# A change to a kernel

A Trainium2 kernel in raw Bass. Each change is traced through the code before it is run; then its result is given, and at the end why.

## The inputs

From the reference program:

~~~python
kernel_name = 'mk_adaln_attn_ffn_d1_seqx_r4_b85a25'
~~~

The reference program's inputs, by name, type and shape:

~~~text
x: float32 [64, 64, 512]
itok_B_1_198: int32 [64]
itok_B_0_6: int32 [64]
L0_cond_weights: float32 [200, 64, 64]
L0_attn_Wq: float32 [512, 512]
L0_attn_bq: float32 [512]
L0_attn_Wk: float32 [512, 256]
L0_attn_bk: float32 [256]
L0_attn_Wv: float32 [512, 256]
L0_attn_bv: float32 [256]
L0_attn_Wo: float32 [512, 512]
L0_attn_bo: float32 [512]
L0_attn_Wr: float32 [512, 16]
L0_attn_br: float32 [16]
L0_cond2_W: float32 [512, 512]
L0_cond2_A: float32 [8, 16, 512]
L0_cond2_Bm: float32 [8, 512, 16]
L0_cond2_scalings: float32 [8]
L0_ffn_gate_W_packed: int32 [4096, 256]
L0_ffn_gate_scales: float32 [4096, 16]
L0_ffn_up_W_packed: int32 [4096, 256]
L0_ffn_up_scales: float32 [4096, 16]
L0_ffn_down_W_packed: int32 [512, 2048]
L0_ffn_down_scales: float32 [512, 128]
~~~

## The kernel

This version passes the check below. Parts that the changes do not touch are left out, as marked.

~~~python
from contextlib import ExitStack
import numpy as np
import concourse.bass as bass
from concourse import mybir
F32 = mybir.dt.float32
F32R = mybir.dt.float32r
I32 = mybir.dt.int32
U32 = mybir.dt.uint32
BF16 = mybir.dt.bfloat16
ALU = mybir.AluOpType
ACT = mybir.ActivationFunctionType
AX_X = mybir.AxisListType.X
# ... lines 13 to 16 left out
TOK = 256
# ... lines 18 to 22 left out
HI, LO = 0, 1
THREE = [(HI, HI), (HI, LO), (LO, HI)]
def build(nc, a, out):
    B, C, D = a["x"].shape
    NCP = a["gate_packed"].shape[0]
# ... lines 28 to 30 left out
    NT = B // NB
# ... lines 32 to 36 left out
    TOPK = C // 2
    MIXES = 4
    assert D == HALF and C == 64 and KC == 4 and NF == 4 and NE == 4 and NCP == 16 and NT == NE * NF
    ATT_SCALE = HD ** -0.5
    h_scr = nc.dram_tensor("h_scratch", (NF, P, NM, 2, 2, HALF), F32, kind="Internal").ap()
    w_scr = nc.dram_tensor("w_scratch", (NCP, 2, P, NM, 2, 256), F32, kind="Internal").ap()
    d_scr = nc.dram_tensor("d_scratch", (NCP, P, 2, 2, 2, 256), F32, kind="Internal").ap()
# ... lines 44 to 49 left out
    with ExitStack() as ctx:
        def sem(name):
            return ctx.enter_context(nc.semaphore(name))
        def sb_in(stack):
            return lambda name, shape, dt: stack.enter_context(nc.sbuf_tensor(name, shape, dt))
        def ps_in(stack):
            return lambda name, shape, dt: stack.enter_context(nc.psum_tensor(name, shape, dt))
        sb = sb_in(ctx)
        packed = sb("packed", [P, 3, 256], I32)
        scales = sb("scales", [P, 3, 256], F32)
        magnitude = sb("magnitude", [P, 2, 256], I32)
        signed_scale = sb("signed_scale", [P, 2, 256], I32)
        lut_line = sb("lut_line", [P, 2, 256], F32)
        lut_v = sb("lut_v", [P, 3, 2, 256], F32)
        w_parts = sb("w_parts", [P, 2, 2, 2, 256], F32R)
        with ExitStack() as token_stage:
            sb = sb_in(token_stage)
            ps = ps_in(token_stage)
            wq = sb("wq", [P, 2, KC, 512], F32R)
            wk = sb("wk", [P, 2, KC, 256], F32R)
            wv = sb("wv", [P, 2, KC, 256], F32R)
            k_diagonal = sb("k_diagonal", [P, 2, NB, 2, 4, C], F32R)
            x_in = sb("x_in", [P, 2, NP, D], F32)
            wo = sb("wo", [P, 2, KC, 512], F32R)
            with ExitStack() as staging:
                w_stage = sb_in(staging)("w_stage", [P, 2, KC, 512], F32)
                wa_stage = sb_in(staging)("wa_stage", [P, KC, P], F32)
                wb_stage = sb_in(staging)("wb_stage", [P, D], F32)
# ... lines 78 to 83 stand in the diff
            q_parts = sb("q_parts", [P, 2, 2, NB, 2, C], F32R)
            w2 = sb("w2", [P, 2, KC, 512], F32R)
            wr = sb("wr", [P, 2, KC, HEADS], F32R)
            wa = sb("wa", [P, 2, KC, P], F32R)
            wb = sb("wb", [P, 2, 512], F32R)
            bq = sb("bq", [P, 4], F32)
            bk = sb("bk", [P, 2], F32)
            bv = sb("bv", [P, 256], F32)
            bo = sb("bo", [P, 512], F32)
            br = sb("br", [HEADS, 1], F32)
            cos = sb("cos", [P, C], F32)
            sin = sb("sin", [P, C], F32)
            identity = sb("identity", [P, P], F32)
            batch_rows = sb("batch_rows", [2 * NB, NB, P], BF16)
            columns = sb("columns", [P, 2], F32)
            adapter_of = sb("adapter_of", [P, B], I32)
            adapter_scale = sb("adapter_scale", [P, 1], F32)
            adapter_mask = sb("adapter_mask", [P, B], F32)
            cond_of = sb("cond_of", [P, B // 2], I32)
            cond_row = sb("cond_row", [P, B // 2], U32)
            mix = sb("mix", [P, MIXES, NP, C], F32)
            mix_tile = sb("mix_tile", [P, 2, NP, 2, C], F32)
            x1 = sb("x1", [P, NP, D], F32)
            z_rows = sb("z_rows", [NB * HEADS, C], F32)
            rank = sb("rank", [NB * HEADS, C], F32)
            top8 = sb("top8", [NB * HEADS, 8], F32)
            key_bias = sb("key_bias", [NB * HEADS, C], BF16)
            bias_rows = sb("bias_rows", [2 * NB, KV_HEADS * C], BF16)
            rope_in = sb("rope_in", [P, 2, 2, TOK], F32)
            rope_sin = sb("rope_sin", [P, 2, TOK], F32)
            v_sb = sb("v_sb", [P, NP, KV_HEADS, HD], F32)
            row_max = sb("row_max", [P, NP, 2, KV_HEADS], F32)
            row_sum = sb("row_sum", [P, NP, 2, KV_HEADS], F32)
            row_inv = sb("row_inv", [P, NP, 2, KV_HEADS], F32)
            xa = sb("xa", [P, TOK], F32)
            z_sb = xa[0:HEADS, :]
            k_whole = sb("k_whole", [P, 2, TOK], F32R)
            xa_parts = sb("xa_parts", [P, 2, TOK], F32R)
            h_mats = sb("h_mats", [P, 2, NM + 1, P], F32)
            h_out = sb("h_out", [P, NM, 2, P], F32R)
            proj = [ps(f"proj{i}", [P, 512], F32) for i in range(3)]
            scores = [ps(f"scores{q}", [P, 2, KV_HEADS, C], F32) for q in range(NP)]
            pT = [bank[:].rearrange("p b (h e) c -> p (b h) (e c)", e=2) for bank in scores]
            pv = ps("pv", [P, 2, 2, 2, C], F32)
            turn = pv[:].rearrange("p g r b c -> p g (r b c)").rearrange("p g (s n) -> p (g s) n", n=P)
        with ExitStack() as ffn_stage:
            sb = sb_in(ffn_stage)
            ps = ps_in(ffn_stage)
            gu_slot = [sb(f"gu_slot{j}", [P, NM, 2, 256], F32R) for j in range(2)]
            h_ahead = [sb("h_ahead0", [P, AHEAD_MATS, 2, 2, HALF], F32R)]
            h_once = sb("h_once", [P, NM - AHEAD_MATS, 2, 2, HALF], F32R)
            acc = sb("acc", [P, 2, NE, D], F32)
            d_slot = [sb(f"d_slot{j}", [P, 2, 2, D], F32R) for j in range(2)]
            copy_p1 = sb("copy_p1", [P, HALF], F32)
            copy_p6 = sb("copy_p6", [P, HALF], F32)
            copy_p5 = sb("copy_p5", [P, HALF], F32)
            gate = sb("gate", [P, 2, HALF], F32)
            up = sb("up", [P, 2, HALF], F32)
            inter_parts = sb("inter_parts", [P, 2, 2, 2, HALF], F32R)
            h_ahead.append(sb("h_ahead1", [P, AHEAD_MATS, 2, 2, HALF], F32R))
            down = [ps(f"down{i}", [P, D], F32) for i in range(4)]
            bank_a = [ps(f"bank_a{i}", [P, HALF], F32) for i in range(2)]
            bank_b = ps("bank_b", [P, HALF], F32)
            bank_c = ps("bank_c", [P, HALF], F32)
        index_ld = sem("index_ld")
        const_ld = sem("const_ld")
        const_made = sem("const_made")
        cond_row_ready = sem("cond_row_ready")
        mix_ld = [sem(f"mix_ld{n}") for n in range(MIXES)]
        raw_ld = [sem(f"raw_ld{n}") for n in range(4)]
        raw_hi, raw_lo = sem("raw_hi"), sem("raw_lo")
# ... lines 155 to 163 left out
        k_cleared, k_hi, k_lo, k_ready = sem("k_cleared"), sem("k_hi"), sem("k_lo"), sem("k_ready")
# ... lines 165 to 204 left out
        AHEAD, BEHIND = "ahead", "behind"
        def uses_before(it, name):
            bank = BANK[name]
            def count(names):
                return sum(BANK[x] == bank for x in names)
            if isinstance(it, str) and it == AHEAD:
                return count(HEAD[:HEAD.index(name)])
            before = USES[:USES.index(name)]
            if isinstance(it, int) and it == 0:
                return count(HEAD) + count([x for x in before if x not in TAIL])
            start = count(HEAD) - count(TAIL)
            if isinstance(it, str) and it == BEHIND:
                return start + (NT - 1) * count(USES) + count(TAIL) + count(BODY) + count(TAIL[:TAIL.index(name)])
            if isinstance(it, int) and it == NT - 1:
                return start + it * count(USES) + count([x for x in before if x not in HEAD])
            return start + it * count(USES) + count(before)
        def full_wait(eng, it, name):
            eng.wait_ge(proj_full[BANK[name]], uses_before(it, name) + 1)
            return proj[BANK[name]]
        def evacuated(eng, it, name):
            eng.wait_ge(proj_free[BANK[name]], uses_before(it, name) + 1 + PRIMED)
        RAW = [("wr", wr, HEADS, 0), ("wk", wk, 256, 1), ("wa", wa, P, 2), ("wb", wb, None, 3),
               ("wq", wq, 512, 0), ("wv", wv, 256, 1), ("wo", wo, 512, 0), ("w2", w2, 512, 1)]
        SPLIT = {name: j + 1 for j, (name, *_) in enumerate(RAW)}
        N_CONST = 11
        stages = [w_stage[:, 0], w_stage[:, 1], wa_stage, wb_stage]
        def stage_uses(j):
            return [i for i in range(j) if RAW[i][3] == RAW[j][3]]
        def raw_views(j):
            _, parts, cols, n = RAW[j]
            if cols is None:
# ... lines 236 to 248 stand in the diff
        FIRST = [m == 0 or STEPS[m - 1][0] != STEPS[m][0] for m in range(NB2)]
        LAST = [m == NB2 - 1 or STEPS[m + 1][0] != STEPS[m][0] for m in range(NB2)]
        NU = 2 * NB2
        FIRST_HALF, SECOND_HALF = 0, 1
        def mat(v, h):
            return h_ahead[v % 2][:, h] if h < AHEAD_MATS else h_once[:, h - AHEAD_MATS]
        GATE_ROW, UP_ROW, THIRD_ROW = range(3)
        ROW = [THIRD_ROW, THIRD_ROW, GATE_ROW, UP_ROW, GATE_ROW, UP_ROW]
        DQ = 8
        WSTEP = [0, 3, 6, 9, 20, 23]
        WSTEPS = 34
        def packed_count(c, k):
            if k in (0, 1):
                return c * 80 + 32
            if k in (3, 4):
                return c * 80 + 80
            return c * 96 + (48 if k == 2 else 96)
        block = ctx.enter_context(nc.Block())
        @block.sync
        def _(sp):
            sp.sem_inc(x1_stored, PRIMED)
            def passed():
                sp.sem_inc(sp_passed, 1)
            sp.dma_start(cond_of[0:C, :], a["cond_index"][0:1, :].to_broadcast([C, B // 2])).then_inc(index_ld, 16)
            sp.dma_start(cond_of[C:P, :], a["cond_index"][1:2, :].to_broadcast([C, B // 2])).then_inc(index_ld, 16)
            sp.dma_start(columns[:], a["columns"]).then_inc(index_ld, 16)
# ... lines 275 to 282 left out
            for dst, src in ((bq, a["bq"]), (bk, a["bk"]), (cos, a["cos"]), (sin, a["sin"]),
                             (identity, a["identity"]), (batch_rows_f, a["batch_rows"]), (br, a["br"])):
                sp.dma_start(dst[:], src).then_inc(const_ld, 16)
# ... lines 286 to 344 left out
            def load_mat(v, h):
                sp.dma_start(mat(v, h).bitcast(F32), h_scr[VISITS[v][0], :, h]).then_inc(h_ld[h], 16)
            def load_acc(v, q):
                sp.dma_start(acc[:, q], out_tiles[VISITS[v][0], :, q]).then_inc(acc_ld[q], 16)
            def store_acc(v, q):
                sp.dma_start(out_tiles[VISITS[v][0], :, q], acc[:, q]).then_inc(acc_stored[q], 16)
            route(AHEAD, 0)
# ... lines 352 to 380 left out
            for n in range(1, NU):
                m, j = divmod(n, 2)
# ... lines 383 to 406 left out
                lead = since - (3 if len(VISITS[v][1]) > 3 else 2)
# ... lines 408 to 420 left out
        def _(pool):
# ... lines 422 to 448 left out
            def split_store(c, n, step, src, parts, dst, order="p n u h -> p n u h"):
# ... lines 450 to 455 left out
                pool.tensor_copy(parts[:, :, HI, :], src).then_inc(w_step, 1)
                pool.wait_ge(w_step, step + 1)
                pool.tensor_tensor(parts[:, :, LO, :], src, parts[:, :, HI, :].bitcast(F32), ALU.subtract).then_inc(w_step, 1)
# ... lines 459 to 464 left out
            def scale_unit(c, k, last=False):
                row = ROW[k]
                s0 = c * WSTEPS + WSTEP[k]
                pool.wait_ge(dq_step, c * 6 * DQ + (k + 1) * DQ)
                pool.tensor_tensor(lut_v[:, row], lut_v[:, row], signed_scale[:].bitcast(F32), ALU.mult).then_inc(w_step, 1)
                if k < 3:
                    load_packed(c, k + 3)
                elif not last:
                    load_packed(c + 1, k - 3)
            def store_unit(c, k):
                row = ROW[k]
                s0 = c * WSTEPS + WSTEP[k]
                if k < 2:
                    split_store(c, k, s0 + 1, lut_v[:, row], w_parts[:, k],
                                d_scr[c].rearrange("p n u k h -> p (n u) k h")[:, :, k], "p n u h -> p (n u) h")
                    return
                chunk = k // 2 - 1
                n0 = 2 + 4 * chunk
                if k % 2 == 0:
                    split_store(c, n0, s0 + 1, lut_v[:, GATE_ROW], w_parts[:, 0], w_scr[c, chunk, :, W_A11:W_A12 + 1])
                    return
                a11, a12 = lut_v[:, GATE_ROW, 0], lut_v[:, GATE_ROW, 1]
                a21, a22 = lut_v[:, UP_ROW, 0], lut_v[:, UP_ROW, 1]
                s1, s2 = lut_v[:, THIRD_ROW, 0], lut_v[:, THIRD_ROW, 1]
                combine(s0 + 1, s1, a21, a22, ALU.add)
                combine(s0 + 2, s2, s1, a11, ALU.subtract)
                split_store(c, n0 + 1, s0 + 3, lut_v[:, THIRD_ROW], w_parts[:, 1], w_scr[c, chunk, :, W_S1:W_S2 + 1])
                combine(s0 + 5, a21, a11, a21, ALU.subtract)
                split_store(c, n0 + 2, s0 + 6, lut_v[:, UP_ROW], w_parts[:, 0], w_scr[c, chunk, :, W_S3:W_A22 + 1])
                combine(s0 + 8, a12, a12, s2, ALU.subtract)
                split_store(c, n0 + 3, s0 + 9, lut_v[:, GATE_ROW, 1:2], w_parts[:, 1, 0:1], w_scr[c, chunk, :, W_S4:W_S4 + 1])
            def spread(it, t, c):
                s0 = (t * 2 + c) * 4
                m = h_mats[:, c]
# ... lines 499 to 502 left out
                pool.tensor_tensor(m[:, H_T1], m[:, H_B12], m[:, H_B11], ALU.subtract).then_inc(h_combined, 1)
                pool.tensor_tensor(m[:, H_T3], m[:, H_B22], m[:, H_B12], ALU.subtract).then_inc(h_combined, 1)
                pool.wait_ge(h_combined, s0 + 1)
                pool.tensor_tensor(m[:, H_T2], m[:, H_B22], m[:, H_T1], ALU.subtract).then_inc(h_combined, 1)
                pool.wait_ge(h_combined, s0 + 3)
                pool.tensor_tensor(m[:, H_T4], m[:, H_B21], m[:, H_T2], ALU.subtract).then_inc(h_combined, 1)
            def iteration(t):
                pool.wait_ge(x1_stored, t * 16 + PRIMED)
                passed()
                pool.wait_ge(turn_used, t * NP + PRIMED)
                passed()
                for q in range(NP):
                    ins = pool.tensor_tensor(x1[:, q, :], x_in[:, t % 2, q, :], bo[:], ALU.add)
                ins.then_inc(residual_ready, 1)
                if t > 0:
                    store_unit(*UNITS[t - 1][-1])
                if t + MIXES < NT:
                    gather(t + MIXES)
                if t > 0:
                    spread(t, t - 1, 0)
                for unit in UNITS[t][:-1]:
                    scale_unit(*unit)
                    store_unit(*unit)
                if t > 0:
                    spread(t, t - 1, 1)
                scale_unit(*UNITS[t][-1])
            pool.wait_ge(const_ld, N_CONST * 16)
            pool.wait_ge(x_ld[0], 16)
            gather(2)
            gather(3)
            load_packed(0, 1)
            load_packed(0, 2)
            for t in range(NT):
                iteration(t)
# ... lines 537 to 542 stand in the diff
                    store_unit(c, k)
            for k in range(6):
                scale_unit(NCP - 1, k, last=True)
                store_unit(NCP - 1, k)
            for q in w_stored:
                pool.wait_ge(q, NCP * 80)
        @block.tensor
        def _(pe):
            def passed():
                pe.sem_inc(pe_passed, 1)
            def ready(it, name):
                pe.wait_ge(proj_free[BANK[name]], uses_before(it, name) + PRIMED)
                return proj[BANK[name]], proj_full[BANK[name]]
            def products(out_ap, pairs, start=True, stop=True):
                for n, (lhsT, rhs) in enumerate(pairs):
                    ins = pe.matmul(out_ap, lhsT, rhs, start=(start and n == 0), stop=(stop and n == len(pairs) - 1))
                return ins
            def mixing(it, t, tt, par):
                pe.wait_ge(x_ld[par], (tt + 1) * 16)
                pe.wait_ge(mix_ready, t * 2 + 2)
                for name, pair in PAIRS.items():
                    bank, done = ready(it, name)
                    for n, c in enumerate(pair):
                        for q in range(NP):
                            ins = pe.matmul(bank[:, n * TOK + q * P:n * TOK + (q + 1) * P], x_in[:, par, q, c * P:(c + 1) * P],
                                            mix_tile[:, par, q].rearrange("p b c -> p (b c)"), start=True, stop=True)
                    ins.then_inc(done, 1)
# ... lines 570 to 595 left out
            def turn_probs(t, q):
                pe.wait_ge(probs_ready, t * NP + q + 1)
                for g in range(KV_HEADS):
                    ins = pe.transpose(pT[q][:, g, :], probs[:, q, g].rearrange("p b c -> p (b c)"), identity[:])
# ... lines 600 to 686 left out
            mixing(AHEAD, 0, 0, 0)
            pe.wait_ge(const_made, 1)
            pe.wait_ge(raw_lo, SPLIT["wr"])
            routing(AHEAD)
            pe.wait_ge(raw_lo, SPLIT["wk"])
            for name in ("k0", "k1"):
                project(AHEAD, name, wk)
            pe.wait_ge(raw_lo, SPLIT["wq"])
            for name in ("q0", "q1", "q2", "q3"):
                project(AHEAD, name, wq)
# ... lines 697 to 730 left out
            def ffn_unit(n):
                m, j = divmod(n, 2)
# ... lines 733 to 756 left out
                pe.wait_ge(up_added[SECOND_HALF], n + 1)
                product(n, bank_b, W_A22, H_T4, start=False).then_inc(p4_full, 1)
            for name in ("h2", "h3"):
                evacuated(pe, BEHIND, name)
            for n in range(NU):
                ffn_unit(n)
            for k in range(8):
                down_chunk(NB2 - 1, k)
        @block.scalar
        def _(act):
            def split(j):
                stage, hi, lo = raw_views(j)
                act.wait_ge(raw_ld[RAW[j][3]], (len(stage_uses(j)) + 1) * 16)
                act.activation(hi, stage, ACT.Copy).then_inc(raw_hi, 1)
            def mix_diagonal(t, par):
                act.wait_ge(mix_ld[t % MIXES], (t // MIXES + 1) * NP * 16)
                for b in range(2):
                    rows = slice(b * C, (b + 1) * C)
                    act.activation(mix_tile[rows, par, :, b, :], mix[rows, t % MIXES, :, :], ACT.Copy).then_inc(mix_ready, 1)
            def mixed(it):
                for name, (c, _) in PAIRS.items():
                    bank = full_wait(act, it, name)
                    act.activation(hs[:, HI, c:c + 2, :].rearrange("p k n -> p (k n)"), bank[:], ACT.Copy).then_inc(hs_hi, 1)
            def logits(it):
                bank = full_wait(act, it, "z")
                act.activation(z_sb, bank[0:HEADS, 0:TOK], ACT.Identity, bias=br[:, 0:1]).then_inc(proj_free[BANK["z"]], 1)
            def rope_bias(it, t, c):
# ... lines 784 to 790 stand in the diff
                act.wait_ge(rope_done, t * 3 + 1)
                act.activation(k_whole[:], rope_in[:, 0], ACT.Copy).then_inc(k_hi, 1)
            def k_place(t, part, heads):
                if part == HI:
                    act.wait_ge(k_hi, t + 1)
# ... lines 796 to 802 stand in the diff
            def q_high(t, gc):
                act.wait_ge(rope_done, t * 3 + gc + 2)
                act.activation(q_parts[:, HI, gc].rearrange("p b r c -> p r b c"), rope_in[:, 1 - gc].rearrange("p r (b c) -> p r b c", c=C),
                               ACT.Copy).then_inc(q_hi, 1)
            def exp(t, q):
                act.wait_ge(scores_used, t * NP + q + 1)
                act.activation(probs[:, q], probs[:, q], ACT.Exp, scale=ATT_SCALE).then_inc(exp_done, 1)
            def probs_turned(t, q):
                act.wait_ge(pT_full, t * NP + q + 1)
                act.activation(probsT[:], pT[q], ACT.Copy).then_inc(pT_used, 1)
            def heads_high(t, q):
                act.wait_ge(pv_full, t * NP + q + 1)
                act.activation(attnT[:, HI].rearrange("p k n -> p (k n)"), pv[:].rearrange("p g r b c -> p (g r b c)"), ACT.Copy).then_inc(pv_hi, 1)
            def rows_high(t, q):
                act.wait_ge(turn_full, t * NP + q + 1)
                act.activation(x1T[:, HI, :, q * P:(q + 1) * P], turn[:], ACT.Copy).then_inc(turn_hi, 1)
            def ranks(it):
                evacuated(act, it, "xa")
                act.activation(xa_parts[:, HI, :], xa[:], ACT.Copy).then_inc(xa_hi, 1)
            def hidden(it, t, n):
                bank = full_wait(act, it, f"h{n}")
                if t > 0:
                    act.wait_ge(h_lo, (t - 1) * 2 + n // 2 + 1)
                m = h_mats[:, n // 2]
                dst = m[:, H_B11:H_B12 + 1:H_B12 - H_B11, :] if n % 2 == 0 else m[:, H_B21:H_B22 + 1:H_B22 - H_B21, :]
                act.activation(dst, bank[:, 0:TOK].rearrange("p (q c) -> p q c", q=NP), ACT.Copy).then_inc(proj_free[BANK[f"h{n}"]], 1)
            def hidden_high(t, c):
# ... lines 830 to 832 left out
                elif t > 0:
                    act.wait_ge(h_stored[1], t * 16)
                act.activation(h_out[:, :, HI, :], h_mats[:, c, 0:NM, :], ACT.Copy).then_inc(h_hi, 1)
            def iteration(t, par, do_tail=True, do_head=True):
# ... lines 837 to 864 left out
                if do_head:
                    k_place(t + 1, HI, range(4))
                heads_high(t, 1)
                if do_head:
                    k_place(t + 1, LO, (0, 1))
                    rope_bias(it, t + 1, 2)
                    k_place(t + 1, LO, (2,))
                    rope_bias(it, t + 1, 3)
                    k_place(t + 1, LO, (3,))
                    for n in (4, 5):
                        rope_bias(it, t + 1, n)
                rows_high(t, 0)
                if do_head:
                    q_high(t + 1, 0)
                if do_tail:
                    hidden_high(t - 1, 1)
                if do_head:
                    q_high(t + 1, 1)
            split(0)
            split(1)
            act.wait_ge(mix_cleared, 1)
            mix_diagonal(0, 0)
            split(2)
            split(3)
            mixed(AHEAD)
            act.wait_ge(const_ld, N_CONST * 16)
            split(4)
            logits(AHEAD)
            rope_bias(AHEAD, 0, 0)
            rope_bias(AHEAD, 0, 1)
            split(5)
            act.wait_ge(k_cleared, 1)
# ... lines 897 to 909 stand in the diff
                iteration(t, t % 2)
            iteration(NT - 1, 1, do_head=False)
            rows_high(NT - 1, 1)
            ranks(BEHIND)
            for n in range(KC):
                hidden(BEHIND, NT - 1, n)
            def copy_product(n, full, copy, copied, readers):
                act.wait_ge(full, n + 1)
                if n >= 1:
                    act.wait_ge(readers, n)
                act.activation(copy[:], bank_a[n % 2][:], ACT.Copy).then_inc(copied, 1)
            def gelu_first(n):
                act.wait_ge(gate_added[FIRST_HALF], n + 1)
                act.activation(gate[:, FIRST_HALF], gate[:, FIRST_HALF], ACT.Gelu_apprx_tanh).then_inc(gelu_done[FIRST_HALF], 1)
            def gelu_second(n):
                act.wait_ge(p3_full, n + 1)
                if n >= 1:
                    act.wait_ge(inter_done[SECOND_HALF], n)
                act.activation(gate[:, SECOND_HALF], bank_a[n % 2][:], ACT.Gelu_apprx_tanh).then_inc(gelu_done[SECOND_HALF], 1)
            def inter_high(n, q):
                m, j = divmod(n, 2)
                act.wait_ge(inter_done[q], n + 1)
                if m >= 1:
                    act.wait_ge(down_full, 8 * (m - 1) + (4 if q == SECOND_HALF else 8))
                act.activation(inter_parts[:, j, HI, q], up[:, q], ACT.Copy).then_inc(inter_hi[q], 1)
            for n in range(NU):
# ... lines 936 to 939 left out
                elif n == 1:
                    hidden_high(NT - 1, 1)
                elif n % 2 == 0:
# ... lines 943 to 951 left out
        def _(dve):
# ... lines 953 to 959 left out
            def dequantise(c, k, first, last):
# ... lines 961 to 963 left out
                for o in range(first, last):
# ... lines 965 to 969 left out
                    elif o == 1:
                        dve.tensor_scalar(magnitude[:, 1], packed[:, b, :], 4, 7, ALU.logical_shift_right, ALU.bitwise_and).then_inc(dq_step, 1)
                    elif o == 2:
                        if k > 0:
                            dve.wait_ge(w_step, c * WSTEPS + WSTEP[k - 1] + 1)
                        elif not start:
                            dve.wait_ge(w_step, c * WSTEPS - WSTEPS + WSTEP[5] + 1)
                        dve.tensor_scalar(signed_scale[:, 0], packed[:, b, :], 28, -2 ** 31, ALU.logical_shift_left, ALU.bitwise_and).then_inc(dq_step, 1)
                    elif o == 3:
                        dve.tensor_scalar(signed_scale[:, 1], packed[:, b, :], 24, -2 ** 31, ALU.logical_shift_left, ALU.bitwise_and).then_inc(dq_step, 1)
                    elif o == 4:
                        dve.wait_ge(dq_step, base + 2)
                        dve.tensor_scalar(lut_line[:], magnitude[:], 2.0, -8.0, ALU.mult, ALU.add).then_inc(dq_step, 1)
                    elif o == 5:
# ... lines 984 to 986 left out
                    elif o == 6:
                        dve.wait_ge(dq_step, base + 5)
                        dve.scalar_tensor_tensor(lut_line[:], magnitude[:], -2.0, lut_line[:], ALU.add, ALU.max).then_inc(dq_step, 1)
                    else:
# ... lines 991 to 993 left out
                        elif k == 1:
                            dve.wait_ge(w_step, c * WSTEPS + WSTEP[1])
                        elif k >= 4:
                            dve.wait_ge(w_step, c * WSTEPS + WSTEP[4])
                        dve.scalar_tensor_tensor(lut_v[:, ROW[k]], magnitude[:], 0.5, lut_line[:], ALU.mult, ALU.max).then_inc(dq_step, 1)
            def split(j):
                stage, hi, lo = raw_views(j)
                dve.wait_ge(raw_hi, j + 1)
                dve.tensor_tensor(lo, stage, hi.bitcast(F32), ALU.subtract).then_inc(raw_lo, 1)
            def mixed(t):
                for name, (c, _) in PAIRS.items():
                    dve.wait_ge(hs_hi, t * 2 + c // 2 + 1)
                    hi, lo = (hs[:, u, c:c + 2, :].rearrange("p k n -> p (k n)") for u in (HI, LO))
                    dve.tensor_tensor(lo, proj[BANK[name]][:], hi.bitcast(F32), ALU.subtract).then_inc(proj_free[BANK[name]], 1)
            def rope(it, t, n):
                values = rope_in[:, n % 2]
                def by_position(buf):
                    return buf.rearrange("p k (b c) -> p (k b) c", c=C)
                s0 = (t * 3 + n) * 3
                if not (isinstance(t, int) and t == 0 and n == 0):
                    dve.wait_ge(rope_done, t * 3 + n)
                    passed()
                for c in (2 * n, 2 * n + 1):
                    evacuated(dve, it, ROPE[c])
                    passed()
                dve.stream_shuffle(rope_sin[:], values, [(i + HD // 2) % HD for i in range(HD)]).then_inc(rope_step, 1)
                dve.wait_ge(rope_step, s0 + 1)
                dve.tensor_tensor(by_position(values), by_position(values), cos[:].unsqueeze(1).to_broadcast([P, 2 * NB, C]), ALU.mult).then_inc(rope_step, 1)
# ... lines 1022 to 1030 stand in the diff
                                  q_parts[:, HI, gc].rearrange("p b r c -> p r b c").bitcast(F32), ALU.subtract).then_inc(q_ready[gc], 1)
            RANK_STEPS = 2 * TOPK // 8 + 1
            def bound_ranks(t):
                dve.wait_ge(z_ld, (t + 1) * 16)
                dve.tensor_scalar(rank[:], z_rows[:], SIGMOID_ONE, SIGMOID_ZERO, ALU.min, ALU.max).then_inc(topk_step, 1)
            def find_eight(t, r):
                dve.wait_ge(topk_step, t * RANK_STEPS + 2 * r + 1)
                passed()
                dve.max(top8[:], rank[:]).then_inc(topk_step, 1)
            def strike_eight(t, r):
                dve.wait_ge(topk_step, t * RANK_STEPS + 2 * r + 2)
                passed()
                dve.match_replace(rank[:], top8[:], rank[:], PICKED).then_inc(topk_step, 1)
            def keys_masked(t):
                dve.wait_ge(topk_step, (t + 1) * RANK_STEPS)
                dve.tensor_scalar(key_bias[:], rank[:], PICKED / 2, MASKED, ALU.is_gt, ALU.mult).then_inc(bias_ready, 1)
            def value(it, q):
                bank = full_wait(dve, it, f"v{q}")
                dve.tensor_tensor(v_sb[:, q].rearrange("p g d -> p (g d)"), bank[:, 0:256], bv[:], ALU.add).then_inc(proj_free[BANK[f"v{q}"]], 1)
            def softmax_shift(t, q):
                dve.wait_ge(scores_full, t * NP + q + 1)
                dve.tensor_reduce(row_max[:, q], scores[q][:], AX_X, ALU.max).then_inc(scores_max, 1)
                dve.wait_ge(scores_max, t * NP + q + 1)
                dve.tensor_tensor(probs[:, q].rearrange("p g b c -> p b g c"), scores[q][:],
                                  row_max[:, q].unsqueeze(3).to_broadcast([P, 2, KV_HEADS, C]), ALU.subtract).then_inc(scores_used, 1)
            def softmax_sum(t, q):
                dve.wait_ge(exp_done, t * NP + q + 1)
                dve.tensor_reduce(row_sum[:, q], probs[:, q].rearrange("p g b c -> p b g c"), AX_X, ALU.add).then_inc(sum_step, 1)
                dve.wait_ge(sum_step, (t * NP + q) * 2 + 1)
                dve.reciprocal(row_inv[:, q], row_sum[:, q]).then_inc(sum_step, 1)
            def normalise(t, q):
                dve.wait_ge(sum_step, (t * NP + q) * 2 + 2)
                pr = probs[:, q].rearrange("p g b c -> p b g c")
                dve.tensor_tensor(pr, pr, row_inv[:, q].unsqueeze(3).to_broadcast([P, 2, KV_HEADS, C]), ALU.mult).then_inc(probs_ready, 1)
            def heads_low(t, q):
                dve.wait_ge(pv_hi, t * NP + q + 1)
                dve.tensor_tensor(attnT[:, LO].rearrange("p k n -> p (k n)"), pv[:].rearrange("p g r b c -> p (g r b c)"),
                                  attnT[:, HI].rearrange("p k n -> p (k n)").bitcast(F32), ALU.subtract).then_inc(pv_used, 1)
            def rows_low(t, q):
                dve.wait_ge(turn_hi, t * NP + q + 1)
                hi, lo = (x1T[:, u, :, q * P:(q + 1) * P] for u in (HI, LO))
                dve.tensor_tensor(lo, turn[:], hi.bitcast(F32), ALU.subtract).then_inc(turn_used, 1)
            def add_residual(it, t, q):
                bank = full_wait(dve, it, f"o{q}")
                if q == 0:
                    dve.wait_ge(residual_ready, t + 1)
                dve.tensor_tensor(x1[:, q, :], bank[:], x1[:, q, :], ALU.add).then_inc(proj_free[BANK[f"o{q}"]], 1)
            def mask_ranks(it, t):
                bank = full_wait(dve, it, "xa")
                dve.tensor_tensor(xa[:].rearrange("p (b c) -> p b c", c=C), bank[:, 0:TOK].rearrange("p (b c) -> p b c", c=C),
                                  adapter_mask[:, bass.ds(t * NB, NB)].unsqueeze(2).to_broadcast([P, NB, C]), ALU.mult).then_inc(proj_free[BANK["xa"]], 1)
            def ranks_low(t):
                dve.wait_ge(xa_hi, t + 1)
                dve.tensor_tensor(xa_parts[:, LO, :], xa[:], xa_parts[:, HI, :].bitcast(F32), ALU.subtract).then_inc(xa_lo, 1)
            def hidden_low(t, c):
                dve.wait_ge(h_hi, t * 2 + c + 1)
                dve.tensor_tensor(h_out[:, :, LO, :], h_mats[:, c, 0:NM, :], h_out[:, :, HI, :].bitcast(F32), ALU.subtract).then_inc(h_lo, 1)
            def iteration(t, do_tail=True, do_head=True):
                it = t
                units = UNITS[t]
                value(it, 0)
                value(it, 1)
# ... lines 1093 to 1098 stand in the diff
                softmax_sum(t, 0)
                if do_tail:
                    ranks_low(t - 1)
                normalise(t, 0)
                softmax_shift(t, 1)
                if do_head:
                    mixed(t + 1)
                if t > 1:
# ... lines 1107 to 1112 stand in the diff
                    dequantise(*units[0], DQ - 1, DQ)
                    dequantise(*units[1], 0, 4)
                if do_head:
                    rope(it, t + 1, 0)
# ... lines 1117 to 1123 stand in the diff
                    bound_ranks(t + 1)
                    find_eight(t + 1, 0)
                add_residual(it, t, 0)
                if do_head:
                    strike_eight(t + 1, 0)
                    find_eight(t + 1, 1)
                dequantise(*units[-1], DQ - 1, DQ)
                if do_head:
                    strike_eight(t + 1, 1)
                    find_eight(t + 1, 2)
                heads_low(t, 1)
                if do_head:
                    for r in range(2, TOPK // 8):
                        if r > 2:
                            find_eight(t + 1, r)
                        strike_eight(t + 1, r)
                    keys_masked(t + 1)
                    rope(it, t + 1, 1)
                    rope(it, t + 1, 2)
                add_residual(it, t, 1)
                rows_low(t, 0)
                if do_head:
                    q_low(t + 1, 0)
                    q_low(t + 1, 1)
            for j in range(4):
                split(j)
            dve.wait_ge(const_ld, N_CONST * 16)
            dve.tensor_copy(batch_rows[:], batch_rows_f[:])
            dve.tensor_scalar(adapter_mask[:], adapter_of[:], columns[:, 1:2], adapter_scale[:, 0:1],
                              ALU.is_equal, ALU.mult).then_inc(const_made, 1)
# ... lines 1154 to 1172 stand in the diff
            iteration(NT - 1, do_head=False)
            rows_low(NT - 1, 1)
            hidden_low(NT - 2, 1)
            mask_ranks(BEHIND, NT - 1)
            ranks_low(NT - 1)
            def gate_first(n):
                dve.wait_ge(p2_full, n + 1)
                dve.wait_ge(p1_copied, n + 1)
                if n >= 1:
                    dve.wait_ge(inter_done[FIRST_HALF], n)
                dve.tensor_tensor(gate[:, FIRST_HALF], bank_c[:], copy_p1[:], ALU.add).then_inc(gate_added[FIRST_HALF], 1)
            def up_second(n):
                dve.wait_ge(p7_full, n + 1)
                dve.wait_ge(p5_copied, n + 1)
                if n >= 1:
                    dve.wait_ge(inter_ready[SECOND_HALF], n)
                dve.tensor_tensor(up[:, SECOND_HALF], bank_b[:], copy_p5[:], ALU.add).then_inc(up_added[SECOND_HALF], 1)
            def up_first(n):
                dve.wait_ge(p4_full, n + 1)
                dve.wait_ge(p6_copied, n + 1)
                if n >= 1:
                    dve.wait_ge(inter_ready[FIRST_HALF], n)
                dve.tensor_tensor(up[:, FIRST_HALF], bank_b[:], copy_p6[:], ALU.add).then_inc(up_added[FIRST_HALF], 1)
            def gelu_times_up(n, q):
                dve.wait_ge(gelu_done[q], n + 1)
                dve.wait_ge(up_added[q], n + 1)
                dve.tensor_tensor(up[:, q], gate[:, q], up[:, q], ALU.mult).then_inc(inter_done[q], 1)
            def inter_low(n, q):
                dve.wait_ge(inter_hi[q], n + 1)
                dve.tensor_tensor(inter_parts[:, n % 2, LO, q], up[:, q], inter_parts[:, n % 2, HI, q].bitcast(F32), ALU.subtract) \
                   .then_inc(inter_ready[q], 1)
            def add_down(m, k):
                if m < 0:
                    return
                q, e = (SECOND_HALF, k) if k < NE else (FIRST_HALF, k - NE)
                turn = 8 * m + k
                if k % NE == 0:
# ... lines 1210 to 1216 stand in the diff
            for n in range(NU):
                m, j = divmod(n, 2)
                if n >= 1:
                    up_first(n - 1)
                    gelu_times_up(n - 1, FIRST_HALF)
                gate_first(n)
                if n == 0:
                    hidden_low(NT - 1, 0)
                dequantised(n - 1, DQ - 1, DQ)
                dequantised(n, 0, 2)
                if n >= 1 and j == 0:
                    inter_low(n - 1, FIRST_HALF)
                dequantised(n, 2, 4)
                up_second(n)
                if n == 1:
                    hidden_low(NT - 1, 1)
                add_down(m - 1, NE * j)
                dequantised(n, 4, 6)
                add_down(m - 1, NE * j + 1)
                dequantised(n, 6, 7)
                gelu_times_up(n, SECOND_HALF)
                add_down(m - 1, NE * j + 2)
                if j == 0:
                    add_down(m - 1, NE * j + 3)
                    inter_low(n, SECOND_HALF)
                else:
# ... lines 1243 to 1257 left out
def kernel(**inputs):
# ... lines 1259 to 1265 left out
    B, C, D = x.shape
    MLP = get("L0_ffn_gate_W_packed").shape[0]
    NCP = MLP // 256
# ... lines 1269 to 1278 left out
    def channel_order(w):
        r = w.shape[0]
        return w.reshape(r, NCP, P, 2).transpose(1, 0, 3, 2).reshape(NCP, r, 256)
    def gate_pack(w):
        return channel_order(w.T).reshape(NCP, 2, P, 2, P).transpose(0, 3, 2, 1, 4).reshape(NCP, 2, P, 256)
# ... lines 1284 to 1290 left out
    arrays = {
# ... lines 1292 to 1313 left out
        "down_packed": get("L0_ffn_down_W_packed").T.reshape(NCP, P, D),
        "down_scales": get("L0_ffn_down_scales").T.reshape(NCP, 8, D),
# ... lines 1316 to 1330 left out
~~~

## The check

Each version is built for the chip and then run in the instruction-level simulator with its race detector on. The run must end, and the outputs must be finite and agree with the reference within bounds. A version can fail by a data race, a semaphore race, a deadlock, NaN or inf, wrong values, a read of memory that it has not written, or a refusal by the build. The simulator fills memory that was never written with NaN and refuses most reads of bytes that still belong to an earlier tile. The race detector takes semaphore waits and drains, with what follows from them, as order. Queue order serves between TensorE's matmuls and transposes, except in the row-tile case below; on another engine it does not order a compute instruction's write after an earlier compute instruction's read, whatever the distance. It also counts as data races, when nothing orders them, two engines on one PSUM bank and 32-partition quadrant, reads included; two matmuls from different row tiles of one tiling mode into one bank and quadrant; and two Pool instructions in which different Q7 cores both read or both write the same 16 partitions, the cores being counted from each operand's start partition. A wait on an engine's compute instruction covers its earlier compute instructions. Most reads of SBUF or PSUM bytes last written under another tensor's name are refused, padding included.

## Change 1, to the kernel above

~~~diff
--- before.py
+++ after.py
@@ -78,6 +78,7 @@
                 batch_rows_f = sb_in(staging)("batch_rows_f", [2 * NB, NB, P], F32)
             probs = sb("probs", [P, NP, KV_HEADS, 2, C], F32)
             probsT = sb("probsT", [P, KV_HEADS, P], F32)
+            first_k_low = probs[:, 0, 0:4].rearrange("p (k g) b c -> p k (g b c)", k=2)
             attnT = sb("attnT", [P, 2, KC, P], F32R)
             x1T = sb("x1T", [P, 2, KC, TOK], F32R)
             hs = sb("hs", [P, 2, KC, TOK], F32R)
@@ -236,13 +237,13 @@
                 return stages[n][:], parts[:, HI, :], parts[:, LO, :]
             return stages[n][:, :, 0:cols], parts[:, HI], parts[:, LO]
         EARLY = 3
-        SLOTS = [2 if t < 2 else 1 for t in range(NT)]
+        SLOTS = [1] * NT
         UNITS = [[divmod(u, 6) for u in range(sum(SLOTS[:t]), sum(SLOTS[:t + 1]))] for t in range(NT)]
-        assert sum(SLOTS) == 6 * EARLY
+        REST = [divmod(u, 6) for u in range(sum(SLOTS), 6 * EARLY)]
         W_A11, W_A12, W_S1, W_S2, W_S3, W_A22, W_S4 = range(NM)
         H_B11, H_B21, H_T2, H_T3, H_T1, H_B22, H_T4, H_B12 = range(NM + 1)
-        VISITS = [(0, range(0, 3)), (1, range(0, 4)), (2, range(0, 5)), (3, range(0, 9)), (0, range(3, 12)),
-                  (1, range(4, 16)), (2, range(5, 16)), (3, range(9, 16)), (0, range(12, 16))]
+        VISITS = [(0, range(0, 3)), (1, range(0, 4)), (2, range(0, 5)), (3, range(0, 8)), (0, range(3, 11)),
+                  (1, range(4, 14)), (2, range(5, 16)), (3, range(8, 16)), (0, range(11, 16)), (1, range(14, 16))]
         STEPS = [(v, block) for v, (_, blocks) in enumerate(VISITS) for block in blocks]
         NV, NB2 = len(VISITS), len(STEPS)
         assert sorted((VISITS[v][0], block) for v, block in STEPS) == [(s, block) for s in range(NF) for block in range(NCP)]
@@ -537,6 +538,9 @@
             spread(BEHIND, NT - 1, 0)
             spread(BEHIND, NT - 1, 1)
             store_unit(*UNITS[NT - 1][-1])
+            for unit in REST:
+                scale_unit(*unit)
+                store_unit(*unit)
             with pool.Fori(EARLY, NCP - 1) as c:
                 for k in range(6):
                     scale_unit(c, k)
@@ -784,7 +788,9 @@
                 name = ROPE[c]
                 bank = full_wait(act, it, name)
                 bias = bk[:, c:c + 1] if c < 2 else bq[:, c - 2:c - 1]
-                if c >= 4:
+                if c >= 4 and it == AHEAD:
+                    act.wait_ge(k_lo, t + 1)
+                elif c >= 4:
                     act.wait_ge(k_ready, (t + 1) * 8)
                 act.activation(rope_in[:, c // 2 % 2, c % 2, :], bank[:, 0:TOK], ACT.Identity, bias=bias).then_inc(proj_free[BANK[name]], 1)
             def k_high(t):
@@ -796,7 +802,7 @@
                     src = k_whole[:]
                 else:
                     act.wait_ge(k_lo, t + 1)
-                    src = rope_in[:, 0]
+                    src = first_k_low if t == 0 else rope_in[:, 0]
                 for i in heads:
                     rows = slice(32 * i, 32 * i + 32)
                     act.activation(k_diagonal[rows, part, :, :, i, :], src[rows].rearrange("p k (b c) -> p b k c", c=C), ACT.Copy).then_inc(k_ready, 1)
@@ -897,13 +903,14 @@
             k_high(0)
             rope_bias(AHEAD, 0, 2)
             rope_bias(AHEAD, 0, 3)
-            k_place(0, HI, range(4))
-            k_place(0, LO, range(4))
-            q_high(0, 0)
+            k_place(0, HI, range(3))
             rope_bias(AHEAD, 0, 4)
             rope_bias(AHEAD, 0, 5)
+            k_place(0, HI, (3,))
+            q_high(0, 0)
+            k_place(0, LO, range(4))
+            q_high(0, 1)
             split(6)
-            q_high(0, 1)
             split(7)
             iteration(0, 0, do_tail=False)
             for t in range(1, NT - 1):
@@ -1022,9 +1029,9 @@
                 dve.tensor_tensor(by_position(rope_sin[:]), by_position(rope_sin[:]), sin[:].unsqueeze(1).to_broadcast([P, 2 * NB, C]), ALU.mult).then_inc(rope_step, 1)
                 dve.wait_ge(rope_step, s0 + 3)
                 dve.tensor_tensor(values, values, rope_sin[:], ALU.add).then_inc(rope_done, 1)
-            def k_low(t):
+            def k_low(t, out):
                 dve.wait_ge(k_hi, t + 1)
-                dve.tensor_tensor(rope_in[:, 0], rope_in[:, 0], k_whole[:].bitcast(F32), ALU.subtract).then_inc(k_lo, 1)
+                dve.tensor_tensor(out, rope_in[:, 0], k_whole[:].bitcast(F32), ALU.subtract).then_inc(k_lo, 1)
             def q_low(t, gc):
                 dve.wait_ge(q_hi, t * 2 + gc + 1)
                 dve.tensor_tensor(q_parts[:, LO, gc].rearrange("p b r c -> p r b c"), rope_in[:, 1 - gc].rearrange("p r (b c) -> p r b c", c=C),
@@ -1093,6 +1100,8 @@
                 if do_tail:
                     rows_low(t - 1, 1)
                 softmax_shift(t, 0)
+                if t == 0:
+                    split(6)
                 if do_tail:
                     mask_ranks(it, t - 1)
                 dequantise(*units[0], 0, 2)
@@ -1107,6 +1116,8 @@
                     hidden_low(t - 2, 1)
                 softmax_sum(t, 1)
                 normalise(t, 1)
+                if t == 0:
+                    split(7)
                 dequantise(*units[0], 2, DQ - 1)
                 heads_low(t, 0)
                 if len(units) > 1:
@@ -1117,7 +1128,7 @@
                 if do_tail:
                     hidden_low(t - 1, 0)
                 if do_head:
-                    k_low(t + 1)
+                    k_low(t + 1, rope_in[:, 0])
                 if len(units) > 1:
                     dequantise(*units[1], 4, DQ - 1)
                 if do_head:
@@ -1154,19 +1165,21 @@
             mixed(0)
             split(4)
             rope(AHEAD, 0, 0)
-            k_low(0)
+            k_low(0, first_k_low)
             rope(AHEAD, 0, 1)
             split(5)
             bound_ranks(0)
-            for r in range(TOPK // 8):
+            find_eight(0, 0)
+            strike_eight(0, 0)
+            find_eight(0, 1)
+            q_low(0, 0)
+            strike_eight(0, 1)
+            for r in range(2, TOPK // 8):
                 find_eight(0, r)
                 strike_eight(0, r)
             keys_masked(0)
-            q_low(0, 0)
             rope(AHEAD, 0, 2)
             q_low(0, 1)
-            split(6)
-            split(7)
             iteration(0, do_tail=False)
             for t in range(1, NT - 1):
                 iteration(t)
@@ -1210,7 +1223,7 @@
                     dve.wait_ge(acc_ld[q], (STEPS[m][0] + 1) * 16)
                 dve.wait_ge(down_full, turn + 1)
                 dve.tensor_tensor(acc[:, q, e], down[turn % 4][:], acc[:, q, e], ALU.add).then_inc(acc_added, 1)
-            LATE = [(c, k) for c in range(EARLY, NCP) for k in range(6)]
+            LATE = REST + [(c, k) for c in range(EARLY, NCP) for k in range(6)]
             def dequantised(n, first, last):
                 if 0 <= n < len(LATE):
                     dequantise(*LATE[n], first, last)
~~~

### Trace

1. Hunks in order.
- `first_k_low` is a view of `probs[:, 0, 0:4]`.
- `SLOTS = [1] * NT`, the new `REST`, and `VISITS` with ten entries.
- Pool runs scale and store for `REST` before its `Fori`.
- `rope_bias` for c >= 4 waits on `k_lo` when AHEAD, otherwise on `k_ready`.
- `k_place` LO reads `first_k_low` at t == 0.
- The ACT prologue is reordered, with `split(6)` after `q_high(0, 1)`.
- `k_low` takes an output operand.
- DVE `split(6)` and `split(7)` move into `iteration(0)`, after `softmax_shift(0, 0)` and `normalise(0, 1)`.
- The DVE prologue writes `first_k_low` and moves `q_low(0, 0)` earlier.
- `LATE` starts with `REST`.

2. Shapes. `k_place` takes 32 rows per head and `stream_shuffle` takes HD entries, so HD = 32. `v_sb` regrouped "p (g d)" takes `bank[:, 0:256]` plus `bv`, so KV_HEADS = 8. TOK = 256 and C = 64 give NB = 4, and NP = 2. `probs[:, 0, 0:4]` is [P, 4, 2, 64], and with k = 2 the view is [P, 2, 256], the shape of `rope_in[:, 0]`. The DVE subtract is fp32 from SBUF to SBUF, and the ACT copy reads 32-row slices at partitions 0, 32, 64 and 96. These operands are legal.

3. Units. NT = 16, so sum(SLOTS) = 16 and `REST` is units 16 and 17, that is (2, 4) and (2, 5). Pool order is (0,0)..(2,3) in the iterations, then (2,4), (2,5), then c = 3..14, then 15. DVE order is the same: `LATE` holds 2 + 78 = 80 entries, and NU = 128 covers them. With one unit, `dequantise(*units[0], 2, DQ - 1)` followed by `dequantise(*units[-1], DQ - 1, DQ)` covers steps 2..7 once. The counts agree.

4. Visits. Slice 0 has 0-3, 3-11, 11-16. Slice 1 has 0-4, 4-14, 14-16. Slice 2 has 0-5, 5-16. Slice 3 has 0-8, 8-16. Each block appears once, so the assertion holds. The sync lines that schedule loads by visit are left out and not judged.

5. `rope_in[:, 0]` reuse in the prologue. `rope_bias(AHEAD, 0, 4)` overwrites `rope_in[:, 0, 0]`. The last earlier readers are ACT `k_high` and DVE `k_low`. `k_high` increments `k_hi`, `k_low` waits `k_hi >= 1` and increments `k_lo`, and the new `act.wait_ge(k_lo, t + 1)` waits for 1. Both reads are over before the write. `k_place(0, LO, ...)` no longer reads `rope_in`. That hazard closes. For t >= 1 the full eight `k_place` copies still precede `rope_bias` 4, so the wait `(t + 1) * 8` is reachable.

6. Prologue cycles. ACT waits `k_lo` 1 after `rope_bias` 0..3; after `split(4)`, DVE reaches `k_low(0)` with only `rope(AHEAD, 0, 0)` and `k_hi` before it. `q_high(0, 0)` waits `rope_done >= 2`; DVE gives it in `rope(AHEAD, 0, 1)`, which needs only biases 2 and 3. DVE `q_low(0, 0)` waits `q_hi` 1, which ACT issues after bias 5. Bias 5 needs the bank filled by PE. `q_high(0, 1)` waits `rope_done` 3, and DVE's `rope(AHEAD, 0, 2)` comes after `q_low(0, 0)`. No cycle appears in the printed lines.

7. Who owns the bytes of `first_k_low`? `w_stage`, `wa_stage`, `wb_stage` and `batch_rows_f` are entered in `staging`, which closes before `probs` is entered. Their space is freed there, and the next allocations take it:
- `w_stage` is 2*4*512*4 = 16384 bytes per partition, at offsets 0-16383 from the staging base.
- `wa_stage` is at 16384-18431, `wb_stage` at 18432-20479, and `batch_rows_f` (4*128*4) at 20480-22527.
- `probs` is 2*8*2*64*4 = 8192 bytes, at 0-8191; `probsT` is 4096, at 8192-12287; `attnT` is 4096, at 12288-16383; `x1T` is 8192, at 16384-24575.

Those four, which the old prologue did not touch, cover all 22528 staging bytes, and `hs`, written early, starts past them. So `probs` is exactly `w_stage[:, 0]`, and `first_k_low` is its first 2048 bytes.

8. Which weights pass through `w_stage[:, 0]`? `RAW` gives slot 0 to wr (0), wq (4) and wo (6). Slot 0 is free for wo once DVE `split(4)` has read wq. DVE order is `split(4)`, `rope(AHEAD, 0, 0)`, `k_low(0, first_k_low)`. The wo DMA fills all 2048 floats of slot 0. ACT waits for it only in `split(6)`, through `raw_ld[0] >= 48`, later than `k_hi`. DVE waits on no `raw_ld` or `raw_hi[7th]` before `k_low(0)`; its printed waits after `split(4)` are `k_hi >= 1` and those of `rope`. Thus nothing on the DVE side orders the `k_low(0)` write after the wo DMA. The line that issues the DMA is left out, but ordering it after `k_low(0)` would need a new wait on `k_lo` or later, and the diff adds none to the sync stream.

9. What follows at that spot. The DMA moves 1 MiB, several microseconds by the Trainium skill's DMA page, while `rope` is a few short vector operations, so the accesses plausibly overlap in time. ACT `k_place(0, LO, ...)` then reads 2048 bytes also written as `w_stage`, before `split(6)` waits on the load. This read and the DMA write are likewise unordered.

10. The second place. DVE `softmax_shift(0, 0)` writes `probs[:, 0]`, the first 4096 bytes of slot 0. DVE `split(6)` now runs after it and reads `w_stage[:, 0]` as `stage`. Those bytes were last written under the name `probs`, so this read is a certain refusal if reached. ACT `split(6)` reads the same stage after `q_high(0, 1)`. `softmax_shift` waits only on `scores_full`, which no printed wait ties to ACT `split(6)`.

11. The third place. `split(7)` reads `w_stage[:, 1]` after `normalise(0, 1)`. `probs_turned(0, 0)` on ACT writes `probsT`, at 8192-12287 inside slot 1, as soon as PE has turned `normalise(0, 0)`'s result. DVE's read for w2 comes after that write, through the `exp_done` wait of `softmax_sum(0, 1)`, so part of its bytes were last written under the name `probsT`, another refusal.

12. Weighing. The unit counts, visits and `rope_in` reuse hold. The staging buffer lies under `probs`, and the change uses `probs` while wo is in flight. The earliest fault is the `k_low(0)` write against the wo DMA write to the same bytes, with no semaphore between them. Behind it stands the certain read of `w_stage` after `softmax_shift`, which would count as another tensor's data. The forecast is a data race first, with the stale-owner read as the alternative.

Verdict before the run: it fails with a data race (chance of passing: 4 in 100).

### Result

The version failed with a data race.

~~~text
RaceCondition: Single-core race (core 0)
WRITE(probs) without proper synchronization with prior op WRITE(w_stage) that updates raw_ld0 to 48, but this WRITE only waited on raw_ld0 >= 32. The prior op is SDMA packets on HWDGE queue of SP (qSPDynamicHW) engines 0,1,2,3,4,5,6,7,8,9,10,11,12,13,14,15 (#24 on engine 0).
Prior Instruction I-84 :  SP DMACopy wait:S[raw_lo]>=5 out=[dt.float32@w_stage_set:[[4096, 128], [512, 4], [1, 512]]] in=[dt.float32@in_wo_set:[[512, 128], [65536, 4], [1, 512]]] queue=qSPDynamicHW mode=Copy oob_is_err=True cce_op=AluOpType.bypass single_packet=False ant_dge_precooked=True  update:S[raw_ld0]+=16
Current Instruction I-22497 : DVE TensorTensor wait:S[k_hi]>=1 out=[dt.float32@probs_set:[[2048, 128], [1, 512]]] in=[dt.float32@rope_in_set:[[1024, 128], [1, 512]], dt.float32@k_whole_set:[[512, 128], [1, 512]]] op=AluOpType.subtract  update:S[k_lo]++1
~~~

## Trying a fix

Step 8 found this race: I-84 is the wo load raising raw_ld0 to 48; I-22497 is k_low(0, first_k_low), ordered only past 32. Steps 10 and 11 give the same overlap for split(6) and split(7). The scratch needs unshared bytes; both splits must precede probs.

~~~diff
--- before.py
+++ after.py
@@ -79,5 +79,4 @@
             probs = sb("probs", [P, NP, KV_HEADS, 2, C], F32)
             probsT = sb("probsT", [P, KV_HEADS, P], F32)
-            first_k_low = probs[:, 0, 0:4].rearrange("p (k g) b c -> p k (g b c)", k=2)
             attnT = sb("attnT", [P, 2, KC, P], F32R)
             x1T = sb("x1T", [P, 2, KC, TOK], F32R)
@@ -122,4 +121,5 @@
             xa_parts = sb("xa_parts", [P, 2, TOK], F32R)
             h_mats = sb("h_mats", [P, 2, NM + 1, P], F32)
+            first_k_low = h_mats[:, 0, 0:4].rearrange("p (k g) c -> p k (g c)", k=2)
             h_out = sb("h_out", [P, NM, 2, P], F32R)
             proj = [ps(f"proj{i}", [P, 512], F32) for i in range(3)]
@@ -1101,6 +1101,4 @@
                     rows_low(t - 1, 1)
                 softmax_shift(t, 0)
-                if t == 0:
-                    split(6)
                 if do_tail:
                     mask_ranks(it, t - 1)
@@ -1117,6 +1115,4 @@
                 softmax_sum(t, 1)
                 normalise(t, 1)
-                if t == 0:
-                    split(7)
                 dequantise(*units[0], 2, DQ - 1)
                 heads_low(t, 0)
@@ -1181,4 +1177,6 @@
             rope(AHEAD, 0, 2)
             q_low(0, 1)
+            split(6)
+            split(7)
             iteration(0, do_tail=False)
             for t in range(1, NT - 1):
~~~

h_mats is F32, outside the staging bytes, and its slice holds the same 512 values. Its first regular write, hidden in iteration 1, likely follows k_place through k_ready and PE. No allocation moves. With both splits before iteration(0), the scores_max wait orders their reads before the probs write. Left-out sync lines, serving ten visits and REST, remain the main risk of a hidden second fault. Chance of passing: 77 in 100.

The patched version passed the check.

The run confirms the patched version as a whole: moving `first_k_low` to `h_mats` and returning both splits passed together, so neither part is proven alone, and it was not run on a chip. The patch cures the fault. It gives up the part of the change that moved DVE's `split(6)` and `split(7)` into `iteration(0)`. The fix says that both splits must precede `probs`, but only `split(6)` reads bytes under `probs`; `split(7)` reads `w_stage[:, 1]`, which lies under `probsT` and `attnT`, so it must precede the writes to those. The forecast's worry about sync lines was a guess at left-out code, and no second fault showed.

## Why change 1 failed

The deciding rule is in the Trainium skill's DMA page: a DMA's data has landed once its full semaphore count has arrived, so a write to the same bytes is safe when it is ordered after that count, or before the DMA is issued; here it is ordered neither way.

Before the change, `k_low` wrote `rope_in[:, 0]`, outside the staging bytes. Both DVE splits stood before `iteration(0)`, and `softmax_shift` waits on its own `scores_max` before it writes `probs`, which covers the earlier DVE reads.

A chip could be harmed: either the low part of K or `wo` could be corrupted. Not run there.

The trace in hindsight. The forecast was right. Steps 7 and 8 decided it and hold: the byte map put `probs` on `w_stage[:, 0]`, and no DVE wait covered the third load of that slot. The issue line of the DMA was left out. Step 8 inferred its place from the lack of a new wait, and the message now prints `raw_lo` >= 5. Step 10 says that `softmax_shift` waits only on `scores_full`, which is not exact: it also waits on `scores_max`, but its own reduce raises that, so nothing there is tied to ACT's `split(6)` and the conclusion stands. The faults of steps 10 and 11 were never reached by a run. The patched version has neither: both splits precede `iteration(0)`, and with it the first writes to `probs[:, 0]` by `softmax_shift(0, 0)` and to `probsT`.

To carry over. When a change writes a tensor earlier, or reads a tensor of a closed allocation stack later, map the bytes of one against the other, and check that the write is ordered after the last DMA into those bytes under the old name, as well as after the last compute read of them.
